# A change to a kernel

A Trainium2 kernel in raw Bass. Each change is traced through the code before it is run; then its result is given, and at the end why.

## The inputs

From the reference program:

~~~python
kernel_name = 'mk_xattn_seq_d4_seqx_r8_bc9e06'
~~~

The reference program's inputs, by name, type and shape:

~~~text
x: float32 [32, 64, 256]
ctx_2048: float32 [32, 64, 256]
mask_1x1xSxS2_fc1: float32 [1, 1, 64, 64]
mask_Bx1xSxS2_ff1: float32 [32, 1, 64, 64]
L0_xattn_w_qk: float32 [64, 64]
L0_xattn_w_v: float32 [64, 64]
L0_xattn_b_v: float32 [64]
L0_xattn_w_t: float32 [64, 64]
L0_xattn_b_t: float32 [64]
L1_xattn_ln1_s: float32 [256]
L1_xattn_ln1_b: float32 [256]
L1_xattn_w_qkv: float32 [256, 768]
L1_xattn_b_qkv: float32 [768]
L1_xattn_w_ao: float32 [256, 256]
L1_xattn_b_ao: float32 [256]
L1_xattn_ln2_s: float32 [256]
L1_xattn_ln2_b: float32 [256]
L1_xattn_w_q: float32 [256, 256]
L1_xattn_b_q: float32 [256]
L1_xattn_w_kv: float32 [256, 512]
L1_xattn_b_kv: float32 [512]
L1_xattn_w_co: float32 [256, 256]
L1_xattn_b_co: float32 [256]
L1_xattn_ln3_s: float32 [256]
L1_xattn_ln3_b: float32 [256]
L1_xattn_w1: float32 [256, 1024]
L1_xattn_b1: float32 [1024]
L1_xattn_w2: float32 [1024, 256]
L1_xattn_b2: float32 [256]
L2_xattn_ln1_s: float32 [256]
L2_xattn_ln1_b: float32 [256]
L2_xattn_w_qkv: float32 [256, 768]
L2_xattn_b_qkv: float32 [768]
L2_xattn_w_ao: float32 [256, 256]
L2_xattn_b_ao: float32 [256]
L2_xattn_ln2_s: float32 [256]
L2_xattn_ln2_b: float32 [256]
L2_xattn_w_q: float32 [256, 256]
L2_xattn_b_q: float32 [256]
L2_xattn_w_kv: float32 [256, 512]
L2_xattn_b_kv: float32 [512]
L2_xattn_w_co: float32 [256, 256]
L2_xattn_b_co: float32 [256]
L2_xattn_ln3_s: float32 [256]
L2_xattn_ln3_b: float32 [256]
L2_xattn_w1: float32 [256, 1024]
L2_xattn_b1: float32 [1024]
L2_xattn_w2: float32 [1024, 256]
L2_xattn_b2: float32 [256]
L3_xattn_ln1_w: float32 [256]
L3_xattn_ln1_b: float32 [256]
L3_xattn_ln2_w: float32 [256]
L3_xattn_ln2_b: float32 [256]
L3_xattn_maa_x: float32 [256]
L3_xattn_maa_w1: float32 [256, 160]
L3_xattn_maa_w2: float32 [5, 32, 256]
L3_xattn_maa_stack: float32 [5, 256]
L3_xattn_time_decay: float32 [256]
L3_xattn_decay_w1: float32 [256, 64]
L3_xattn_decay_w2: float32 [64, 256]
L3_xattn_faaaa: float32 [32, 8]
L3_xattn_Wr: float32 [256, 256]
L3_xattn_Wk: float32 [256, 256]
L3_xattn_Wv: float32 [256, 256]
L3_xattn_Wg: float32 [256, 256]
L3_xattn_Wo: float32 [256, 256]
L3_xattn_gn_w: float32 [256]
L3_xattn_gn_b: float32 [256]
L3_xattn_ffn_maa_k: float32 [256]
L3_xattn_ffn_maa_r: float32 [256]
L3_xattn_ffn_Wk: float32 [256, 256]
L3_xattn_ffn_Wr: float32 [256, 256]
L3_xattn_ffn_Wv: float32 [256, 256]
~~~

## The kernel

This version passes the check below. Parts that the changes do not touch are left out, as marked.

~~~python
from contextlib import ExitStack
import numpy as np
import concourse.bass as bass
from concourse import mybir
F32 = mybir.dt.float32
ALU = mybir.AluOpType
ACT = mybir.ActivationFunctionType
AX = mybir.AxisListType.X
P = 128
B, S, D = 32, 64, 256
T = B * S
NP = 4
GT = NP * P
GB = GT // S
NG = T // GT
NC = D // P
NH, HD = 16, 16
NPAIR = NH // 2
PF = 2 * HD
NR = P // PF
NPP = NPAIR // 2
VW = PF + 1
# ... lines 23 to 31 left out
def packed(**sets):
    cols, spans, at = {}, {}, 0
    for s, parts in sets.items():
# ... lines 35 to 40 left out
WL, WL_SETS, WL_COLS = packed(first=(("qk", 2 * D), ("v", D)), middle=(("ao", D), ("k2", D), ("v2", D), ("q2", D)),
# ... lines 42 to 45 left out
RL, RL_SETS, RL_COLS = packed(first=(("bv", D),), middle=(("bao", D), ("bv2", D), ("bco", D)), last=(("b2", D),))
WC = {}
_at = 0
for _n, _w in (("maa1", NMAA * RMAA), ("dec1", RDEC), ("r", D), ("k", D), ("v", D), ("g", D), ("o", D),
               ("fk", D), ("fr", D), ("fv", D)):
    WC[_n] = (_at, _at + _w)
    _at += _w
WC_COLS = _at
VC = {n: 2 * i for i, n in enumerate(("ln1_w", "ln1_b", "ln2_w", "ln2_b", "maa_x", "st0", "st1", "st2", "st3", "st4",
                                      "decay", "u", "gn_w", "gn_b", "fmk", "fmr"))}
VC_COLS = 2 * len(VC)
def build(nc, io):
    ctx = ExitStack()
    with ctx:
        def sb(name, *shape):
            return ctx.enter_context(nc.sbuf_tensor(name, [P, *shape], F32))
# ... lines 62 to 68 stand in the diff
                   "red": (RS, P), "head_ones": (P,), "head_mean": (P,)}
        size = lambda shape: int(np.prod(shape))
        area = sb("area", max(sum(map(size, sizes_b.values())), sum(map(size, sizes_c.values()))))
        weights = {"ident": sb("ident", P)}
        for sizes in (sizes_b, sizes_c):
            at = 0
            for n, shape in sizes.items():
                dims = " ".join("abcd"[:len(shape)])
                weights[n] = area[:, at:at + size(shape)].rearrange(f"p ({dims}) -> p {dims}", **dict(zip("abcd", shape)))
                at += size(shape)
        with ExitStack() as layer_ctx:
            def sb(name, *shape):
                return layer_ctx.enter_context(nc.sbuf_tensor(name, [P, *shape], F32))
            weights |= {
# ... lines 83 to 90 stand in the diff
    loads = [(w["vl"][:, vl], io["vl"][layer][:, vl]),
             (w["rl"][:, rl], io["rl"][layer:layer + 1, rl].broadcast_to([P, rl.stop - rl.start])),
             (w["wl"][:, :, wl], io["wl"][layer].rearrange("(c p) n -> p c n", p=P)[:, :, wl])]
    if s == "last":
        loads.append((w["w2"][:, :, :], io["w2"][layer].rearrange("(c p) n -> p c n", p=P)))
    return loads
def load_c_weights(w, io):
    return [(w["vc"], io["vc"]), (w["wc"], io["wc"].rearrange("(c p) n -> p c n", p=P)),
            (w["maa2a"], io["maa2"][0:P, :]), (w["maa2b"][0:RMAA, :], io["maa2"][P:NMAA * RMAA, :]),
# ... lines 100 to 114 stand in the diff
        att = sb("att", 2, 4, D)
# ... lines 116 to 306 stand in the diff
            return ctx.enter_context(nc.sbuf_tensor("b_" + name, [P, *shape], F32))
        def sem(name):
            return ctx.enter_context(nc.semaphore("b_" + name))
        def sems(n, name):
            return [sem(f"{name}{i + 1}") for i in range(n)]
        x_in, x_cur, x_mlp, x_out = sb("x_in", NP, D), sb("x_cur", NP, D), sb("x_mlp", NP, D), sb("x_out", NP, D)
        enc = sb("enc", NC, GT)
        raw_mask, cross_mul, cross_add = sb("raw_mask", GB, S), sb("cross_mul", GB, S), sb("cross_add", GB, S)
        self_mul, self_add = sb("self_mul", S), sb("self_add", S)
# ... lines 316 to 324 stand in the diff
        inv_sum, c_tok = sb("inv_sum", 2, NPAIR), sb("c_tok", 2, P)
        cT = sb("cT", 2, GT)
        pre, poly = sb("pre", 4, GT), sb("poly", 4, GT)
# ... lines 328 to 334 stand in the diff
        sc_ps, mul_ok, add_ok, max_ok, sub_ok, exp_ok = (sem(n) for n in ("sc_ps", "mul_ok", "add_ok", "max_ok", "sub_ok", "exp_ok"))
        pT_ps, pT_ok, v_sum_ps, inv_ok, tok_ok, c_ps, c_ok = (sem(n) for n in ("pT_ps", "pT_ok", "v_sum_ps", "inv_ok", "tok_ok", "c_ps", "c_ok"))
        o_ps, res_ok = sem("o_ps"), sem("res_ok")
        hid_ps, pre_ok, sq_ok, poly_ok, arg_ok, th_ok, g_ok = (sem(n) for n in ("hid_ps", "pre_ok", "sq_ok", "poly_ok", "arg_ok", "th_ok", "g_ok"))
        m_ps, out_ok = sem("m_ps"), sem("out_ok")
        rows = x_mid.rearrange("(g p q) d -> g q p d", p=NP, q=P)
        enc_cols = io["ctxT"].rearrange("(c p) (g t) -> g p c t", p=P, g=NG)
        mask_rows = io["cross_mask"].rearrange("(g b q) k -> g q b k", b=GB, q=S)
        def weight(n, c, a=0, b=None):
            lo, hi = WL[n]
            return w["wl"][:, c, lo + a:hi if b is None else lo + b]
        def vec(n, i, f=slice(0, P)):
            return w["vl"][f, VL[n][0] + i:VL[n][0] + i + 1]
        def row(n):
            return w["rl"][:, slice(*RL[n])]
        def tile(a, n, p):
            return (2 * n + a) * NP + p
        def after(engine, semaphore, count):
            if not (isinstance(count, int) and count == 0):
                engine.wait_ge(semaphore, count)
        SC, PT, CX, YB = 0, 2, 4, 6
        CT, OUT = CX, CX + 1
        V2_BANK = (YB, SC + 1)
        block = ctx.enter_context(nc.Block())
        @block.sync
        def _(sp):
            def one(view, group):
                return view[bass.ds(group, 1)].rearrange("g p c t -> (g p) c t")
# ... lines 363 to 365 left out
            def load_mask(n, src):
                sp.wait_ge(cmask_ok, 2 * n)
                for par in range(2):
                    sp.dma_start(raw_mask[par * S:(par + 1) * S, :, :], src).then_inc(ld_mask, 16)
            def load_x(n, src):
                sp.wait_ge(res_ok, tile(0, n, 0) - NP)
                sp.dma_start(x_in[:, :, :], src).then_inc(ld_x, 16)
            def store(n, dst):
                sp.wait_ge(out_ok, NP * n + 2 * NP)
                sp.dma_start(dst, x_out[:, :, :]).then_inc(stored, 16)
                sp.wait_ge(stored, 16 * n + 16)
                sp.sem_inc(out_free, 1)
            def reload(s):
                for dst, src in load_set(w, io, 1, s):
                    sp.dma_start(dst, src).then_inc(ld_set[s], 16)
            def mark_ready(s, layer):
                sp.wait_ge(ld_set[s], 16 * SETS[s] * (layer + 1))
                sp.sem_inc(ready[s], NG)
            sp.dma_start(x_in[:, :, :], rows[0]).then_inc(ld_x, 16)
# ... lines 385 to 387 left out
            sp.sem_inc(out_free, 1)
# ... lines 389 to 399 left out
            for done, count in ((q_ok, 4), (k_ok, 2), (v_ok, 2)):
                sp.wait_ge(done[0], count * NG)
            reload("first")
            load_x(n + 2, rows[0])
            store(n, rows[n])
            mark_ready("first", 1)
            n = NG - 1
            load_enc(n + 1, enc_cols[0])
            load_mask(n + 1, mask_rows[0])
            for done, count in ((q_ok, 4), (k_ok, 2), (v_ok, 2)):
                sp.wait_ge(done[1], count * NG)
            sp.wait_ge(bias_ok[1], NP * NG)
            reload("middle")
            mark_ready("middle", 1)
            load_x(n + 2, rows[1])
            store(n, rows[n])
            reload("last")
            mark_ready("last", 1)
            with sp.Fori(NG, TURNS - 2) as it:
                load_enc(it + 1, one(enc_cols, it - (NG - 1)))
                load_mask(it + 1, one(mask_rows, it - (NG - 1)))
                load_x(it + 2, one(rows, it - (NG - 2)))
                store(it, one(rows, it - NG))
            n = TURNS - 2
            load_enc(n + 1, enc_cols[NG - 1])
            load_mask(n + 1, mask_rows[NG - 1])
            store(n, rows[NG - 2])
            sp.wait_ge(v_sum_ps, tile(1, TURNS - 1, 0))
            for dst, src in load_c_weights(w, io):
                sp.dma_start(dst, src).then_inc(ld_c, 16)
            store(TURNS - 1, rows[NG - 1])
# ... lines 431 to 437 stand in the diff
                    x = (x_in, x_cur)[ln]
                    pool.tensor_tensor(x[:, p, :], x[:, p, :], row(("bao", "bco")[ln]), ALU.add).then_inc(bias_ok[ln], 1)
                else:
                    pool.wait_ge(res_ok, tile(1, n, p) + 1)
                    pool.wait_ge(out_ok, NP * n + NP)
                    pool.tensor_tensor(x_mlp[:, p, :], x_cur[:, p, :], row("b2"), ALU.add).then_inc(bias_ok[ln], 1)
            def add_mask(a, n, p):
                pool.wait_ge(mul_ok, tile(a, n, p) + 1)
                t = sc[:, p % 2, :, :, :]
                if a == 0:
                    m = self_add[:, :].unsqueeze(1).broadcast_to([P, 2 * NPAIR, S])
                    t = t.rearrange("q b i k -> q (b i) k")
                else:
                    m = cross_add[:, 2 * p:2 * p + 2, :].unsqueeze(2).broadcast_to([P, 2, NPAIR, S])
                pool.tensor_tensor(t, t, m, ALU.add).then_inc(add_ok, 1)
            def inv_std(a, n, p):
                pool.wait_ge(var_ok[1], tile(a, n, p) + 1)
                pool.tensor_tensor(rstd[:, p:p + 1], var[:, p:p + 1], minus_half[:, p:p + 1], ALU.pow).then_inc(rstd_ok[1], 1)
            def inv_std_first(n):
                pool.wait_ge(var_ok[0], NP * n + NP)
                pool.tensor_tensor(rstd[:, :], var[:, :], minus_half[:, :], ALU.pow).then_inc(rstd_ok[0], NP)
            def cube(n, j):
                pool.wait_ge(poly_ok, NJ * n + j + 1)
                pool.tensor_tensor(poly[:, j % 4, :], poly[:, j % 4, :], pre[:, j % 4, :], ALU.mult).then_inc(arg_ok, 1)
            def cross(n, nxt):
# ... lines 463 to 518 left out
        def _(pe):
            pe.wait_ge(ld_b, 16 * N_B_CONST)
            pe.wait_ge(zero_ok, N_ZERO)
# ... lines 522 to 541 left out
            def first_norm_T(n):
                if not isinstance(n, int):
                    pe.wait_ge(out_ok, NP * n)
# ... lines 545 to 585 left out
            def probs_T(a, n, p):
                pe.wait_ge(exp_ok, tile(a, n, p) + 1)
# ... lines 588 to 616 left out
            def third_norm_T(n, nxt):
# ... lines 618 to 620 left out
                else:
                    pe.wait_ge(out_ok, NP * n + NP)
# ... lines 623 to 632 left out
            def mlp_out(n, p):
                if p == 0:
                    pe.wait_ge(sq_ok, NJ * n + NJ - 1)
                elif p >= 2:
                    pe.wait_ge(out_ok, NP * n + NP + p - 1)
# ... lines 638 to 643 left out
            def cross(n, nxt):
# ... lines 645 to 724 left out
        def _(act):
            act.wait_ge(ld_b, 16 * N_B_CONST)
            act.wait_ge(zero_ok, N_ZERO)
# ... lines 728 to 733 left out
            def queries(a, n, c):
                act.wait_ge(q_ps[a], 2 * n + c + 1)
                for par in range(2):
                    act.activation(qM[a][:, c, :, par, :], ps[:, (YB, PT)[a] + c, :].rearrange("f (b q) -> f b q", q=S), ACT.Identity,
                                   bias=vec(("bq", "bq2")[a], 2 * c + par), scale=w["parity"][:, par:par + 1]).then_inc(q_ok[a], 1)
            def keys(a, n, c):
                act.wait_ge(k_ps[a], 2 * n + c + 1)
                for r in range(NR):
                    f = slice(r * PF, (r + 1) * PF)
                    op = act.activation(kB[a][f, c, :, r, :], ps[f, YB + c, :].rearrange("f (b k) -> f b k", k=S), ACT.Identity,
                                        bias=vec(("bk", "bk2")[a], c, f))
                op.then_inc(k_ok[a], 1)
            def exps(a, n, p):
                act.wait_ge(sub_ok, tile(a, n, p) + 1)
                t = sc[:, p % 2, :, :, :].rearrange("q b i k -> q (b i k)")
                act.activation(t, t, ACT.Exp).then_inc(exp_ok, 1)
            def copy_pT(a, n, p):
                for b in range(2):
                    act.wait_ge(pT_ps, 2 * tile(a, n, p) + b + 1)
                    act.activation(pT[:, b, :, :].rearrange("k i q -> k (i q)"), ps[:, PT + b, :], ACT.Copy).then_inc(pT_ok, 1)
            def copy_cT(a, n, p):
                act.wait_ge(c_ps, tile(a, n, p) + 1)
                act.activation(cT[:, :, p * P:(p + 1) * P].rearrange("f h (b q) -> f b h q", b=2),
                               ps[:, CT, 0:D].rearrange("f (b h q) -> f b h q", b=2, h=2), ACT.Copy).then_inc(c_ok, 1)
            def pre_square(n, j):
# ... lines 759 to 761 left out
                act.activation(pre[:, j % 4, :], ps[:, YB + j % 2, :], ACT.Identity, bias=vec("b1", j)).then_inc(pre_ok, 1)
                act.activation(poly[:, j % 4, :], ps[:, YB + j % 2, :], ACT.Square, bias=vec("b1", j)).then_inc(sq_ok, 1)
# ... lines 764 to 767 left out
            def cross(n, nxt):
# ... lines 769 to 830 left out
                    tanh(last, 6)
                    tanh(last, 7)
                norm_out(1, n)
                queries(1, n, 0)
                queries(1, n, 1)
            norm_out(0, 0)
            act.wait_ge(ready["middle"], 1)
            queries(0, 0, 0)
            queries(0, 0, 1)
            for a in range(2):
                for c in range(2):
                    keys(a, 0, c)
            self_attention(0, None)
            with act.Fori(0, TURNS - 1) as it:
                cross(it, it + 1)
                self_attention(it + 1, it)
# ... lines 847 to 860 stand in the diff
            dve.tensor_scalar(self_mul[:, :], w["self_mask"][:, :], HD ** -0.5, None, ALU.mult).then_inc(smask_ok, 1)
            dve.tensor_scalar(self_add[:, :], w["self_mask"][:, :], 10000.0, -10000.0, ALU.mult, ALU.add).then_inc(smask_ok, 1)
            dve.wait_ge(smask_ok, 2)
            def stats(s, count, src, tiles):
                for p in tiles:
                    dve.bn_stats(bn[:, p, :], src[:, p, :]).then_inc(bn_ok[s], 1)
                dve.wait_ge(bn_ok[s], count + tiles[-1] + 1)
                dve.memset(gate_mark[:, :], 0.0)
                for p in tiles:
                    dve.bn_aggr(mv[:, p, :], bn[:, p, :]).then_inc(mv_ok[s], 1)
                for p in tiles:
                    dve.wait_ge(mv_ok[s], count + p + 1)
                    dve.tensor_scalar(var[:, p:p + 1], mv[:, p, 1:2], EPS, None, ALU.add).then_inc(var_ok[s], 1)
            def norm(s, count, src, p):
                dve.wait_ge(rstd_ok[s], count + p + 1)
                dve.tensor_scalar(xc[:, p, :], src[:, p, :], mv[:, p, 0:1], rstd[:, p:p + 1], ALU.subtract, ALU.mult).then_inc(xc_ok[s], 1)
            def first_norm(n):
                dve.wait_ge(ld_x, 16 * n + 16)
                stats(0, NP * n, x_in, range(NP))
                if not isinstance(n, int):
                    dve.wait_ge(ln_ps[1], n)
                for p in range(NP):
                    norm(0, NP * n, x_in, p)
            def values(a, n, half):
                dve.wait_ge(v_ps[a], 2 * n + half + 1)
                for odd in range(2):
                    h = slice(odd * S, (odd + 1) * S)
                    r = row(("bv", "bv2")[a])[h, odd * P:(odd + 1) * P]
                    op = dve.tensor_tensor(vP[a][h, 4 * half:4 * half + 4, :, odd * VW:odd * VW + PF],
                                           ps[h, (YB + half, V2_BANK[half])[a], :].rearrange("k (b i e) -> k b i e", b=4, e=PF),
                                           r.rearrange("k (i e) -> k i e", e=PF).unsqueeze(1).broadcast_to([S, 4, NPP, PF]), ALU.add)
                op.then_inc(v_ok[a], 1)
            def cross_masks(n):
                dve.wait_ge(ld_mask, 32 * n + 32)
                dve.tensor_scalar(cross_mul[:, :, :], raw_mask[:, :, :], HD ** -0.5, None, ALU.mult).then_inc(cmask_ok, 1)
                dve.tensor_scalar(cross_add[:, :, :], raw_mask[:, :, :], 10000.0, -10000.0, ALU.mult, ALU.add).then_inc(cmask_ok, 1)
                dve.wait_ge(cmask_ok, 2 * n + 2)
            def mask(a, n, p):
                dve.wait_ge(sc_ps, tile(a, n, p) + 1)
                if a == 0:
                    dve.tensor_tensor(sc[:, p % 2, :, :, :].rearrange("q b i k -> q (b i) k"),
                                      ps[:, SC:SC + 2, :].rearrange("q b (i k) -> q (b i) k", k=S),
                                      self_mul[:, :].unsqueeze(1).broadcast_to([P, 2 * NPAIR, S]), ALU.mult).then_inc(mul_ok, 1)
                else:
                    dve.tensor_tensor(sc[:, p % 2, :, :, :], ps[:, SC:SC + 2, :].rearrange("q b (i k) -> q b i k", k=S),
                                      cross_mul[:, 2 * p:2 * p + 2, :].unsqueeze(2).broadcast_to([P, 2, NPAIR, S]),
                                      ALU.mult).then_inc(mul_ok, 1)
            def subtract_max(a, n, p):
                dve.wait_ge(add_ok, tile(a, n, p) + 1)
                t = sc[:, p % 2, :, :, :].rearrange("q b i k -> q (b i) k")
                dve.tensor_reduce(neg_max[:, p % 2, :], t, AX, ALU.max, negate=True).then_inc(max_ok, 1)
                dve.wait_ge(max_ok, tile(a, n, p) + 1)
                dve.tensor_tensor(t, t, neg_max[:, p % 2, :].unsqueeze(2).broadcast_to([P, 2 * NPAIR, S]), ALU.add).then_inc(sub_ok, 1)
            def normalize(a, n, p):
                dve.wait_ge(v_sum_ps, tile(a, n, p) + 1)
                pairs = ps[:, CX:CX + 2, 0:NPAIR * VW].rearrange("q b (i v) -> q b i v", v=VW)
                dve.reciprocal(inv_sum[:, :, :], pairs[:, :, :, PF:VW].rearrange("q b i v -> q b (i v)")).then_inc(inv_ok, 1)
                dve.wait_ge(inv_ok, tile(a, n, p) + 1)
# ... lines 919 to 924 left out
            def residual(a, n, p):
# ... lines 926 to 929 left out
                dve.tensor_tensor(x_cur[:, p, :], ps[:, OUT, 0:D], (x_in, x_cur)[a][:, p, :], ALU.add).then_inc(res_ok, 1)
# ... lines 931 to 934 left out
            def cubic(n, j):
                dve.wait_ge(sq_ok, NJ * n + j + 1)
                t = poly[:, j % 4, :]
                dve.tensor_scalar(t, t, 0.044715, 1.0, ALU.mult, ALU.add).then_inc(poly_ok, 1)
            def gelu(n, j):
                dve.wait_ge(th_ok, NJ * n + j + 1)
                dve.scalar_tensor_tensor(act_g[:, j, :], poly[:, j % 4, :], 1.0, pre[:, j % 4, :], ALU.add, ALU.mult).then_inc(g_ok, 1)
            def result(n, p):
                if p == 0:
                    dve.wait_ge(out_free, n + 1)
                dve.wait_ge(m_ps, NP * n + p + 1)
                dve.wait_ge(bias_ok[2], NP * n + p + 1)
                dve.scalar_tensor_tensor(x_out[:, p, :], ps[:, YB + p % 2, 0:D], 0.5, x_mlp[:, p, :], ALU.mult, ALU.add).then_inc(out_ok, 1)
            def cross(n, nxt):
# ... lines 949 to 1047 left out
def phase_c(nc, io, ps, w, x_mid, ld_c):
    ctx = ExitStack()
    with ctx:
        def sb(name, *shape):
            return ctx.enter_context(nc.sbuf_tensor("c_" + name, [P, *shape], F32))
        def sem(name):
            return ctx.enter_context(nc.semaphore("c_" + name))
# ... lines 1055 to 1058 left out
        x_in, x_cur, x_out = sb("x_in", NP, D), sb("x_cur", NP, D), sb("x_out", NP, D)
# ... lines 1060 to 1062 left out
        minus_half, eps = sb("minus_half", NP), sb("eps", 1)
# ... lines 1064 to 1073 left out
        ruk, att, sqr, nrm = sb("ruk", NC, GT), sb("att", NC, GT), sb("sqr", NC, GT), sb("nrm", NC, GT)
        gn_var, gn_rstd = sb("gn_var", NC, GT), sb("gn_rstd", NC, GT)
        oT = sb("oT", NC, GT)
        relu, kk, rr, ff = sb("relu", NC, GT), sb("kk", NC, GT), sb("rr", NP, D), sb("ff", 2, D)
        ld_x, ld_s, stored, out_free = sem("ld_x"), sem("ld_s"), sem("stored"), sem("out_free")
        const_ok = sem("const_ok")
        bn_ok, mv_ok, var_ok, rstd_ok, xc_ok, ln_ps, xn_ok = (sem(n) for n in ("bn_ok", "mv_ok", "var_ok", "rstd_ok", "xc_ok", "ln_ps", "xn_ok"))
        state_ok, sx_ok, xx_ok, maa_ps, maa_ok = (sem(n) for n in ("state_ok", "sx_ok", "xx_ok", "maa_ps", "maa_ok"))
        mix_ps, mix_ok, x5_ok, proj_ps = (sem(n) for n in ("mix_ps", "mix_ok", "x5_ok", "proj_ps"))
        dec_ok, dexp_ok, decay_ok, k_ok, v_ok, r_ok, th_ok, gg_ok = (sem(n) for n in ("dec_ok", "dexp_ok", "decay_ok", "k_ok", "v_ok", "r_ok", "th_ok", "gg_ok"))
        ruk_ok, ruk_ps, vb_ps, kv_ok, st_ok, rs_ok, red_ps, bonus_ok, att_ok = (sem(n) for n in ("ruk_ok", "ruk_ps", "vb_ps", "kv_ok", "st_ok", "rs_ok", "red_ps", "bonus_ok", "att_ok"))
        mean_ps, dm_ok, sqr_ok, var_ps, gvar_ok, grstd_ok, nrm_ok, gn_ok, o_ok = (sem(n) for n in ("mean_ps", "dm_ok", "sqr_ok", "var_ps", "gvar_ok", "grstd_ok", "nrm_ok", "gn_ok", "o_ok"))
        o_ps, res_ok, ff_in_ok, kk_ps, relu_ok, kk_ok, rr_ps, rr_ok, ff_ps, ff_ok, out_ok = (sem(n) for n in ("o_ps", "res_ok", "ff_in_ok", "kk_ps", "relu_ok", "kk_ok", "rr_ps", "rr_ok", "ff_ps", "ff_ok", "out_ok"))
        rows = x_mid.rearrange("(g p q) d -> g q p d", p=NP, q=P)
# ... lines 1088 to 1095 left out
        LN, MAA, MIX, PROJ, VB, RED, MEAN, VAR, OUT, KK, RR, FF = 0, 2, 4, 0, 4, 6, 1, 4, 6, 2, 4, 6
# ... lines 1097 to 1099 left out
        def _(sp):
            def store(it):
                sp.wait_ge(out_ok, NP * it + NP)
                sp.dma_start(out_rows[bass.ds(it, 1)].rearrange("g q p d -> (g q) p d"), x_out[:, :, :]).then_inc(stored, 16)
                sp.wait_ge(stored, 16 * it + 16)
                sp.sem_inc(out_free, 1)
            def flat(ap):
                return ap.rearrange("q a b -> q (a b)") if len(ap.shape) == 3 else ap.rearrange("q a b c -> q (a b c)")
            sp.dma_start(x_in[:, :, :], rows[0]).then_inc(ld_x, 16)
            sp.dma_start(flat(s0[:, :, :]), io["s0"][0]).then_inc(ld_s, 16)
            sp.dma_start(flat(prev[:, :, :, :]), io["prev"][0]).then_inc(ld_s, 16)
            sp.sem_inc(out_free, 1)
            with sp.Fori(0, NG - 1) as it:
                sp.wait_ge(state_ok, 3 * it + 3)
                sp.dma_start(flat(s0[:, :, :]), io["s0"][bass.ds(it + 1, 1)].rearrange("g q n -> (g q) n")).then_inc(ld_s, 16)
                sp.dma_start(flat(prev[:, :, :, :]), io["prev"][bass.ds(it + 1, 1)].rearrange("g q n -> (g q) n")).then_inc(ld_s, 16)
                sp.wait_ge(res_ok, NP * it + NP)
                sp.dma_start(x_in[:, :, :], rows[bass.ds(it + 1, 1)].rearrange("g q p d -> (g q) p d")).then_inc(ld_x, 16)
# ... lines 1118 to 1140 left out
        def _(pe):
            pe.wait_ge(ld_c, 16 * N_C_CONST)
            with pe.Fori(0, NG) as it:
# ... lines 1144 to 1168 left out
                def project(n, name, m0):
                    pe.wait_ge(x5_ok, NMAA * NC * it + n * NC + NC)
                    for c in range(NC):
                        bank_free(m0 + c)
                        for k in range(NC):
                            mm = pe.matmul(ps[:, PROJ + (m0 + c) % 4, :], weight(name, k, c * P, (c + 1) * P), x5[:, n % 2, k, :],
                                           start=(k == 0), stop=(k == NC - 1))
                        mm.then_inc(proj_ps, 1)
# ... lines 1177 to 1411 left out
def kernel(**inputs):
# ... lines 1413 to 1470 left out
    same = (i // RS) == (j // RS)
# ... lines 1472 to 1476 left out
    arrays, io = {}, {}
    for name, v in lay.items():
        arrays["in_" + name] = np.ascontiguousarray(v, dtype=f4)
        io[name] = nc.dram_tensor("in_" + name, v.shape, mb.dt.float32, kind="ExternalInput").ap()
    io["out"] = nc.dram_tensor("out_x", (T, D), mb.dt.float32, kind="ExternalOutput").ap()
# ... lines 1482 to 1484 left out
~~~

## The check

Each version is built for the chip and then run in the instruction-level simulator with its race detector on. The run must end, and the outputs must be finite and agree with the reference within bounds. A version can fail by a data race, a semaphore race, a deadlock, NaN or inf, wrong values, a read of memory that it has not written, or a refusal by the build. The simulator fills memory that was never written with NaN and refuses most reads of bytes that still belong to an earlier tile.

## Change 1, to the kernel above

~~~diff
--- before.py
+++ after.py
@@ -62,7 +62,7 @@
         ps = ctx.enter_context(nc.psum_tensor("ps", [P, 8, 512], F32))
         x_mid = nc.dram_tensor("x_mid", [T, D], F32, kind="Internal").ap()
         sem = lambda n: ctx.enter_context(nc.semaphore(n))
-        ld_b, ld_c = sem("ld_b"), sem("ld_c")
+        ld_b, ld_c, zero_ok = sem("ld_b"), sem("ld_c"), sem("zero_ok")
         ld_set = {s: sem("ld_" + s) for s in SETS}
         sizes_b = {"self_q": (NC, GB, 2, S), "self_k": (NC, GB, NR, S), "self_v": (GB, NPP, 2 * VW)}
         sizes_c = {"wc": (NC, WC_COLS), "maa2a": (D,), "maa2b": (D,), "dec2": (D,), "vc": (VC_COLS,), "sel": (RS, P),
@@ -83,8 +83,9 @@
                 "wl": sb("wl", NC, WL_COLS), "w2": sb("w2", NJ, D), "vl": sb("vl", VL_COLS), "rl": sb("rl", RL_COLS),
                 "self_mask": sb("self_mask", S), "parity": sb("parity", 2),
             }
-            phase_a(nc, io, ps, weights, x_mid, ld_b, ld_set)
-            phase_b(nc, io, ps, weights, x_mid, ld_b, ld_c, ld_set)
+            weights |= {"cross" + n[4:]: sb("cross" + n[4:], *shape) for n, shape in sizes_b.items()}
+            phase_a(nc, io, ps, weights, x_mid, ld_b, ld_set, zero_ok)
+            phase_b(nc, io, ps, weights, x_mid, ld_b, ld_c, ld_set, zero_ok)
         phase_c(nc, io, ps, weights, x_mid, ld_c)
 def load_set(w, io, layer, s):
     wl, vl, rl = (slice(*spans[s]) for spans in (WL_SETS, VL_SETS, RL_SETS))
@@ -100,15 +101,18 @@
             (w["dec2"][0:RDEC, :], io["dec2"]), (w["sel"], io["sel"]), (w["red"], io["red"]),
             (w["head_ones"], io["head_ones"]), (w["head_mean"], io["head_mean"])]
 N_B_CONST = 4
-N_ZERO = 9
+N_ZERO = 8
 N_C_CONST = 9
-def phase_a(nc, io, ps, w, x_mid, ld_b, ld_set):
+def phase_a(nc, io, ps, w, x_mid, ld_b, ld_set, zero_ok):
     ctx = ExitStack()
     with ctx:
         def sb(name, *shape):
             return ctx.enter_context(nc.sbuf_tensor("a_" + name, [P, *shape], F32))
         def sem(name):
             return ctx.enter_context(nc.semaphore("a_" + name))
+        TILES = NG * NP
+        LEAD = 3
+        OUT_CREDIT = 2
         x_in, y_in, x_keep, x_out = (sb(n, NP, D) for n in ("x_in", "y_in", "x_keep", "x_out"))
         w0, bv, bt = sb("w0", 3, P), sb("bv", P), sb("bt", 1)
         qk = sb("qk", 2, 2, D)
@@ -116,191 +120,186 @@
         neg_max, row_sum, row_inv = sb("neg_max", NP, 4), sb("row_sum", NP, 4), sb("row_inv", NP, 4)
         xv_b, xv_n = sb("xv_b", 2, D), sb("xv_n", 2, D)
         col_inv, diff, gate = sb("col_inv", 2, D), sb("diff", 2, D), sb("gate", 2, D)
-        ld_w, ld_xy, stored, out_free = sem("ld_w"), sem("ld_xy"), sem("stored"), sem("out_free")
+        ld_w, stored, out_free = sem("ld_w"), sem("stored"), sem("out_free")
+        ld_xy = [sem(f"ld_xy{p}") for p in range(NP)]
         proj_ps, qk_ok, xv_ps, xvb_ok, xvn_ok = sem("proj_ps"), sem("qk_ok"), sem("xv_ps"), sem("xvb_ok"), sem("xvn_ok")
         en_ps, max_ok, exp_ok, inv_ok = sem("en_ps"), sem("max_ok"), sem("exp_ok"), sem("inv_ok")
         xr_ps, eps_ok, col_ok, xrn_ok, diff_ok = (sem("xr_ps"), sem("eps_ok"), sem("col_ok"), sem("xrn_ok"),
                                                   sem("diff_ok"))
         t_ps, gate_ok, keep_ok, out_ok = sem("t_ps"), sem("gate_ok"), sem("keep_ok"), sem("out_ok")
-        x_rows = io["x"].rearrange("(g p q) d -> g q p d", p=NP, q=P)
-        y_rows = io["ctx"].rearrange("(g p q) d -> g q p d", p=NP, q=P)
-        o_rows = x_mid.rearrange("(g p q) d -> g q p d", p=NP, q=P)
+        x_rows = io["x"].rearrange("(t q) d -> t q d", q=P)
+        y_rows = io["ctx"].rearrange("(t q) d -> t q d", q=P)
+        o_rows = x_mid.rearrange("(t q) d -> t q d", q=P)
         EN, PROJ, TPS, XV, XR = 0, 4, 5, 6, 7
+        def after(engine, semaphore, count):
+            if not (isinstance(count, int) and count <= 0):
+                engine.wait_ge(semaphore, count)
+        def run(engine, stages):
+            def step(t, p, fixed):
+                for ahead, stage in stages:
+                    if not fixed or 0 <= t + ahead < TILES:
+                        stage(t + ahead, (p + ahead) % NP)
+            for t in range(-LEAD, 0):
+                step(t, t % NP, True)
+            with engine.Fori(0, NG - 1) as it:
+                for p in range(NP):
+                    step(NP * it + p, p, False)
+            for t in range(TILES - NP, TILES):
+                step(t, t % NP, True)
         block = ctx.enter_context(nc.Block())
         @block.sync
         def _(sp):
+            def load(t, p):
+                x, y = ((x_rows[t], y_rows[t]) if isinstance(t, int) else
+                        (rows[bass.ds(t, 1)].rearrange("t q d -> (t q) d") for rows in (x_rows, y_rows)))
+                sp.dma_start(x_in[:, p, :], x).then_inc(ld_xy[p], 16)
+                sp.dma_start(y_in[:, p, :], y).then_inc(ld_xy[p], 16)
+            def reload(t, p):
+                sp.wait_ge(xv_ps, t - NP + 1)
+                sp.wait_ge(keep_ok, t - NP + 1)
+                load(t, p)
+            def store(t, p):
+                sp.wait_ge(out_ok, OUT_CREDIT + t + 1)
+                dst = o_rows[t] if isinstance(t, int) else o_rows[bass.ds(t, 1)].rearrange("t q d -> (t q) d")
+                sp.dma_start(dst, x_out[:, p, :]).then_inc(stored, 16)
+                sp.wait_ge(stored, 16 * t + 16)
+                sp.sem_inc(out_free, 1)
+            sp.sem_inc(out_free, NP)
             sp.dma_start(w0[:, :, :], io["w0"]).then_inc(ld_w, 16)
-            sp.dma_start(x_in[:, :, :], x_rows[0]).then_inc(ld_xy, 16)
-            sp.dma_start(y_in[:, :, :], y_rows[0]).then_inc(ld_xy, 16)
-            sp.dma_start(bv[:, :], io["bv0"].broadcast_to([P, P])).then_inc(ld_w, 16)
-            sp.dma_start(bt[:, :], io["bt0"]).then_inc(ld_w, 16)
+            for t in range(NP):
+                load(t, t)
+                if t == 0:
+                    sp.dma_start(bv[:, :], io["bv0"].broadcast_to([P, P])).then_inc(ld_w, 16)
+                    sp.dma_start(bt[:, :], io["bt0"]).then_inc(ld_w, 16)
             for s in SETS:
                 for dst, src in load_set(w, io, 0, s):
                     sp.dma_start(dst, src).then_inc(ld_set[s], 16)
-            sp.sem_inc(out_free, 1)
             with sp.Fori(0, NG - 1) as it:
-                sp.wait_ge(xv_ps, NP * it + NP)
-                sp.wait_ge(keep_ok, NP * it + NP)
-                sp.dma_start(x_in[:, :, :], x_rows[bass.ds(it + 1, 1)].rearrange("g q p d -> (g q) p d")).then_inc(ld_xy, 16)
-                sp.dma_start(y_in[:, :, :], y_rows[bass.ds(it + 1, 1)].rearrange("g q p d -> (g q) p d")).then_inc(ld_xy, 16)
-                sp.wait_ge(out_ok, NP * it + NP)
-                sp.dma_start(o_rows[bass.ds(it, 1)].rearrange("g q p d -> (g q) p d"), x_out[:, :, :]).then_inc(stored, 16)
-                sp.wait_ge(stored, 16 * it + 16)
-                sp.sem_inc(out_free, 1)
-            sp.wait_ge(out_ok, NP * NG)
-            sp.dma_start(o_rows[NG - 1], x_out[:, :, :]).then_inc(stored, 16)
-            sp.wait_ge(stored, 16 * NG)
+                for p in range(NP):
+                    reload(NP * it + NP + p, p)
+                    store(NP * it + p, p)
+            for t in range(TILES - NP, TILES):
+                store(t, t % NP)
         @block.gpsimd
         def _(pool):
             pool.dma_start(w["ident"][:, :], io["ident"]).then_inc(ld_b, 16)
             pool.dma_start(w["self_mask"][0:S, :], io["self_mask"]).then_inc(ld_b, 16)
             pool.dma_start(w["self_mask"][S:P, :], io["self_mask"]).then_inc(ld_b, 16)
             pool.dma_start(w["parity"][:, :], io["parity"]).then_inc(ld_b, 16)
-            with pool.Fori(0, NG) as it:
-                pool.wait_ge(out_free, it + 1)
-                for p in range(NP):
-                    pool.wait_ge(gate_ok, NP * it + p + 1)
-                    pool.tensor_tensor(x_out[:, p, :], x_keep[:, p, :], gate[:, p % 2, :], ALU.add).then_inc(out_ok, 1)
+            pool.memset(x_out[:, :, 0:1], 0.0).then_inc(out_ok, OUT_CREDIT)
+            for a in ("self", "cross"):
+                pool.memset(w[a + "_k"][:, :, :, :, :], 0.0).then_inc(zero_ok, 1)
+                pool.memset(w[a + "_v"][:, :, :, :], 0.0).then_inc(zero_ok, 1)
+            pool.wait_ge(zero_ok, 4)
+            for a in ("self", "cross"):
+                for odd in range(2):
+                    pool.memset(w[a + "_v"][odd * S:(odd + 1) * S, :, :, odd * VW + PF:odd * VW + VW], 1.0).then_inc(zero_ok, 1)
+            pool.wait_ge(zero_ok, N_ZERO)
+            def add(t, p):
+                pool.wait_ge(gate_ok, t + 1)
+                pool.wait_ge(out_free, t + 1)
+                pool.tensor_tensor(x_out[:, p, :], x_keep[:, p, :], gate[:, p % 2, :], ALU.add).then_inc(out_ok, 1)
+            run(pool, ((0, add),))
         @block.tensor
         def _(pe):
             pe.wait_ge(ld_w, 16 * 3)
-            with pe.Fori(0, NG) as it:
-                pe.wait_ge(ld_xy, 32 * it + 32)
-                def project(p):
-                    if p >= 1:
-                        pe.wait_ge(qk_ok, NP * it + p)
-                    pe.matmul(ps[:, PROJ, 0:D], w0[:, 0, :], y_in[:, p, :], start=True, stop=True)
-                    pe.matmul(ps[:, PROJ, D:2 * D], w0[:, 0, :], x_in[:, p, :], start=True, stop=True).then_inc(proj_ps, 1)
-                    if p >= 1:
-                        pe.wait_ge(xvb_ok, NP * it + p)
+            def project(t, p):
+                pe.wait_ge(ld_xy[p], 32 // NP * (t - p) + 32)
+                after(pe, qk_ok, t)
+                pe.matmul(ps[:, PROJ, 0:D], w0[:, 0, :], y_in[:, p, :], start=True, stop=True)
+                pe.matmul(ps[:, PROJ, D:2 * D], w0[:, 0, :], x_in[:, p, :], start=True, stop=True).then_inc(proj_ps, 1)
+                after(pe, xvb_ok, t)
+                for j in range(2):
+                    mm = pe.matmul(ps[:, XV, j * P:(j + 1) * P], x_in[:, p, j * P:(j + 1) * P], w0[:, 1, :],
+                                   start=True, stop=True)
+                mm.then_inc(xv_ps, 1)
+            def energy(t, p):
+                pe.wait_ge(qk_ok, t + 1)
+                after(pe, exp_ok, t - 1)
+                for j in range(2):
+                    for b in range(2):
+                        h = slice(b * S, (b + 1) * S)
+                        mm = pe.matmul(ps[:, EN + 2 * (p % 2) + b, j * D:(j + 1) * D],
+                                       qk[h, p % 2, 0, j * P:(j + 1) * P], qk[h, p % 2, 1, :], start=True, stop=True)
+                mm.then_inc(en_ps, 1)
+            def read_out(t, p):
+                pe.wait_ge(exp_ok, t + 1)
+                pe.wait_ge(xvn_ok, t + 1)
+                after(pe, xrn_ok, t)
+                for b in range(2):
                     for j in range(2):
-                        mm = pe.matmul(ps[:, XV, j * P:(j + 1) * P], x_in[:, p, j * P:(j + 1) * P], w0[:, 1, :],
-                                       start=True, stop=True)
-                    mm.then_inc(xv_ps, 1)
-                def energy(p):
-                    pe.wait_ge(qk_ok, NP * it + p + 1)
-                    if p >= 2:
-                        pe.wait_ge(exp_ok, NP * it + p - 1)
+                        pe.matmul(ps[b * S:(b + 1) * S, XR, 0:D], xv_n[:, p % 2, (2 * b + j) * S:(2 * b + j + 1) * S],
+                                  att[:, p % 2, 2 * b + j, :], start=(j == 0), stop=(j == 1))
+                for b in range(2):
                     for j in range(2):
-                        for b in range(2):
-                            h = slice(b * S, (b + 1) * S)
-                            mm = pe.matmul(ps[:, EN + 2 * (p % 2) + b, j * D:(j + 1) * D],
-                                           qk[h, p % 2, 0, j * P:(j + 1) * P], qk[h, p % 2, 1, :], start=True, stop=True)
-                    mm.then_inc(en_ps, 1)
-                def read_out(p):
-                    pe.wait_ge(exp_ok, NP * it + p + 1)
-                    pe.wait_ge(xvn_ok, NP * it + p + 1)
-                    if p >= 1:
-                        pe.wait_ge(xrn_ok, NP * it + p)
-                    for b in range(2):
-                        for j in range(2):
-                            pe.matmul(ps[b * S:(b + 1) * S, XR, 0:D], xv_n[:, p % 2, (2 * b + j) * S:(2 * b + j + 1) * S],
-                                      att[:, p % 2, 2 * b + j, :], start=(j == 0), stop=(j == 1))
-                    for b in range(2):
-                        for j in range(2):
-                            mm = pe.matmul(ps[b * S:(b + 1) * S, XR, D:2 * D],
-                                           row_inv[:, p, 2 * b + j:2 * b + j + 1].broadcast_to([P, S]),
-                                           att[:, p % 2, 2 * b + j, :], start=(j == 0), stop=(j == 1))
-                    mm.then_inc(xr_ps, 1)
-                def mix_out(p):
-                    pe.wait_ge(diff_ok, NP * it + p + 1)
-                    if p >= 1:
-                        pe.wait_ge(gate_ok, NP * it + p)
-                    pe.matmul(ps[:, TPS, 0:D], w0[:, 2, :], diff[:, p % 2, :], start=True, stop=True).then_inc(t_ps, 1)
-                project(0)
-                project(1)
-                energy(0)
-                for p in range(NP):
-                    if p + 2 < NP:
-                        project(p + 2)
-                    if p + 1 < NP:
-                        energy(p + 1)
-                    read_out(p)
-                    if p >= 1:
-                        mix_out(p - 1)
-                mix_out(NP - 1)
+                        mm = pe.matmul(ps[b * S:(b + 1) * S, XR, D:2 * D],
+                                       row_inv[:, p, 2 * b + j:2 * b + j + 1].broadcast_to([P, S]),
+                                       att[:, p % 2, 2 * b + j, :], start=(j == 0), stop=(j == 1))
+                mm.then_inc(xr_ps, 1)
+            def mix_out(t, p):
+                pe.wait_ge(diff_ok, t + 1)
+                after(pe, gate_ok, t)
+                pe.matmul(ps[:, TPS, 0:D], w0[:, 2, :], diff[:, p % 2, :], start=True, stop=True).then_inc(t_ps, 1)
+            run(pe, ((3, project), (2, energy), (1, read_out), (0, mix_out)))
         @block.scalar
         def _(act):
             act.wait_ge(ld_w, 16 * 3)
-            with act.Fori(0, NG) as it:
-                def copy_qk(p):
-                    act.wait_ge(proj_ps, NP * it + p + 1)
-                    if p >= 2:
-                        act.wait_ge(en_ps, NP * it + p - 1)
-                    act.activation(qk[:, p % 2, :, :].rearrange("q a d -> q (a d)"), ps[:, PROJ, :], ACT.Copy).then_inc(qk_ok, 1)
-                def exps(p):
-                    act.wait_ge(max_ok, NP * it + p + 1)
-                    if p >= 2:
-                        act.wait_ge(xr_ps, NP * it + p - 1)
-                    for i in range(4):
-                        a = act.activation(att[:, p % 2, i, :], ps[:, EN + 2 * (p % 2) + i // 2, (i % 2) * D:(i % 2 + 1) * D],
-                                           ACT.Exp, bias=neg_max[:, p, i:i + 1], accum_out=row_sum[:, p, i:i + 1])
-                    a.then_inc(exp_ok, 1)
-                def relu(p):
-                    act.wait_ge(t_ps, NP * it + p + 1)
-                    if p >= 2:
-                        act.wait_ge(out_ok, NP * it + p - 1)
-                    act.activation(gate[:, p % 2, :], ps[:, TPS, 0:D], ACT.Relu, bias=bt[:, 0:1]).then_inc(gate_ok, 1)
-                act.wait_ge(ld_xy, 32 * it + 32)
-                act.wait_ge(out_free, it + 1)
-                act.activation(x_keep[:, :, :], x_in[:, :, :], ACT.Copy).then_inc(keep_ok, NP)
-                copy_qk(0)
-                copy_qk(1)
-                for p in range(NP):
-                    exps(p)
-                    if p + 2 < NP:
-                        copy_qk(p + 2)
-                    if p >= 2:
-                        relu(p - 2)
-                relu(NP - 2)
-                relu(NP - 1)
+            def copy_qk(t, p):
+                act.wait_ge(proj_ps, t + 1)
+                after(act, en_ps, t - 1)
+                act.activation(qk[:, p % 2, :, :].rearrange("q a d -> q (a d)"), ps[:, PROJ, :], ACT.Copy).then_inc(qk_ok, 1)
+            def keep(t, p):
+                after(act, out_ok, OUT_CREDIT + t - NP + 1)
+                act.activation(x_keep[:, p, :], x_in[:, p, :], ACT.Copy).then_inc(keep_ok, 1)
+            def exps(t, p):
+                act.wait_ge(max_ok, t + 1)
+                after(act, xr_ps, t - 1)
+                for i in range(4):
+                    a = act.activation(att[:, p % 2, i, :], ps[:, EN + 2 * (p % 2) + i // 2, (i % 2) * D:(i % 2 + 1) * D],
+                                       ACT.Exp, bias=neg_max[:, p, i:i + 1], accum_out=row_sum[:, p, i:i + 1])
+                a.then_inc(exp_ok, 1)
+            def relu(t, p):
+                act.wait_ge(t_ps, t + 1)
+                act.wait_ge(out_ok, OUT_CREDIT + t - 1)
+                act.activation(gate[:, p % 2, :], ps[:, TPS, 0:D], ACT.Relu, bias=bt[:, 0:1]).then_inc(gate_ok, 1)
+            run(act, ((3, copy_qk), (2, exps), (0, relu), (3, keep)))
         @block.vector
         def _(dve):
             dve.wait_ge(ld_w, 16 * 3)
-            with dve.Fori(0, NG) as it:
-                def row_max(p):
-                    dve.wait_ge(en_ps, NP * it + p + 1)
-                    dve.tensor_reduce(neg_max[:, p, :],
-                                      ps[:, EN + 2 * (p % 2):EN + 2 * (p % 2) + 2, :].rearrange("q e (j m) -> q (e j) m", j=2),
-                                      AX, ALU.max, negate=True).then_inc(max_ok, 1)
-                def values(p):
-                    dve.wait_ge(xv_ps, NP * it + p + 1)
-                    dve.tensor_tensor(xv_b[:, p % 2, :].rearrange("q (j c) -> q j c", j=2),
-                                      ps[:, XV, 0:D].rearrange("q (j c) -> q j c", j=2),
-                                      bv[:, :].unsqueeze(1).broadcast_to([P, 2, P]), ALU.add).then_inc(xvb_ok, 1)
-                def scale_values(p):
-                    dve.wait_ge(exp_ok, NP * it + p + 1)
-                    dve.reciprocal(row_inv[:, p, :], row_sum[:, p, :]).then_inc(inv_ok, 1)
-                    dve.wait_ge(inv_ok, NP * it + p + 1)
-                    dve.wait_ge(xvb_ok, NP * it + p + 1)
-                    if p >= 2:
-                        dve.wait_ge(xr_ps, NP * it + p - 1)
-                    dve.tensor_tensor(xv_n[:, p % 2, :].rearrange("q (b j c) -> q b j c", b=2, j=2),
-                                      xv_b[:, p % 2, :].rearrange("q (j b c) -> q b j c", b=2, j=2),
-                                      row_inv[:, p, :].rearrange("q (b j) -> q b j", b=2).unsqueeze(3).broadcast_to([P, 2, 2, S]),
-                                      ALU.mult).then_inc(xvn_ok, 1)
-                def difference(p):
-                    dve.wait_ge(xr_ps, NP * it + p + 1)
-                    dve.tensor_scalar(col_inv[:, p % 2, :], ps[:, XR, D:2 * D], 1e-7, None, ALU.add).then_inc(eps_ok, 1)
-                    dve.wait_ge(eps_ok, NP * it + p + 1)
-                    dve.reciprocal(col_inv[:, p % 2, :], col_inv[:, p % 2, :]).then_inc(col_ok, 1)
-                    dve.wait_ge(col_ok, NP * it + p + 1)
-                    if p >= 2:
-                        dve.wait_ge(t_ps, NP * it + p - 1)
-                    dve.tensor_tensor(diff[:, p % 2, :], ps[:, XR, 0:D], col_inv[:, p % 2, :], ALU.mult).then_inc(xrn_ok, 1)
-                    dve.wait_ge(xrn_ok, NP * it + p + 1)
-                    dve.wait_ge(keep_ok, NP * it + p + 1)
-                    dve.tensor_tensor(diff[:, p % 2, :], x_keep[:, p, :], diff[:, p % 2, :], ALU.subtract).then_inc(diff_ok, 1)
-                values(0)
-                for p in range(NP):
-                    row_max(p)
-                    scale_values(p)
-                    if p + 1 < NP:
-                        values(p + 1)
-                    if p >= 1:
-                        difference(p - 1)
-                difference(NP - 1)
-def phase_b(nc, io, ps, w, x_mid, ld_b, ld_c, ld_set):
+            def row_max(t, p):
+                dve.wait_ge(en_ps, t + 1)
+                dve.tensor_reduce(neg_max[:, p, :],
+                                  ps[:, EN + 2 * (p % 2):EN + 2 * (p % 2) + 2, :].rearrange("q e (j m) -> q (e j) m", j=2),
+                                  AX, ALU.max, negate=True).then_inc(max_ok, 1)
+            def values(t, p):
+                dve.wait_ge(xv_ps, t + 1)
+                after(dve, xvn_ok, t - 1)
+                dve.tensor_tensor(xv_b[:, p % 2, :].rearrange("q (j c) -> q j c", j=2),
+                                  ps[:, XV, 0:D].rearrange("q (j c) -> q j c", j=2),
+                                  bv[:, :].unsqueeze(1).broadcast_to([P, 2, P]), ALU.add).then_inc(xvb_ok, 1)
+            def scale_values(t, p):
+                dve.wait_ge(exp_ok, t + 1)
+                dve.reciprocal(row_inv[:, p, :], row_sum[:, p, :]).then_inc(inv_ok, 1)
+                dve.wait_ge(inv_ok, t + 1)
+                dve.wait_ge(xvb_ok, t + 1)
+                after(dve, xr_ps, t - 1)
+                dve.tensor_tensor(xv_n[:, p % 2, :].rearrange("q (b j c) -> q b j c", b=2, j=2),
+                                  xv_b[:, p % 2, :].rearrange("q (j b c) -> q b j c", b=2, j=2),
+                                  row_inv[:, p, :].rearrange("q (b j) -> q b j", b=2).unsqueeze(3).broadcast_to([P, 2, 2, S]),
+                                  ALU.mult).then_inc(xvn_ok, 1)
+            def difference(t, p):
+                dve.wait_ge(xr_ps, t + 1)
+                dve.tensor_scalar(col_inv[:, p % 2, :], ps[:, XR, D:2 * D], 1e-7, None, ALU.add).then_inc(eps_ok, 1)
+                dve.wait_ge(eps_ok, t + 1)
+                dve.reciprocal(col_inv[:, p % 2, :], col_inv[:, p % 2, :]).then_inc(col_ok, 1)
+                dve.wait_ge(col_ok, t + 1)
+                after(dve, t_ps, t - 1)
+                dve.tensor_tensor(diff[:, p % 2, :], ps[:, XR, 0:D], col_inv[:, p % 2, :], ALU.mult).then_inc(xrn_ok, 1)
+                dve.wait_ge(xrn_ok, t + 1)
+                dve.wait_ge(keep_ok, t + 1)
+                dve.tensor_tensor(diff[:, p % 2, :], x_keep[:, p, :], diff[:, p % 2, :], ALU.subtract).then_inc(diff_ok, 1)
+            run(dve, ((3, values), (2, row_max), (1, difference), (2, scale_values)))
+def phase_b(nc, io, ps, w, x_mid, ld_b, ld_c, ld_set, zero_ok):
     ctx = ExitStack()
     with ctx:
         def sb(name, *shape):
@@ -316,9 +315,7 @@
         bn, mv, var, rstd, xc = sb("bn", NP, 6), sb("mv", NP, 2), sb("var", NP), sb("rstd", NP), sb("xc", NP, D)
         minus_half, gate_mark = sb("minus_half", NP), sb("gate_mark", 1)
         hT = sb("hT", NC, GT)
-        qM = [w["self_q"], sb("cross_q", NC, GB, 2, S)]
-        kB = [w["self_k"], sb("cross_k", NC, GB, NR, S)]
-        vP = [w["self_v"], sb("cross_v", GB, NPP, 2 * VW)]
+        qM, kB, vP = ([w[a + n] for a in ("self", "cross")] for n in ("_q", "_k", "_v"))
         sc = sb("sc", 2, 2, NPAIR, S)
         neg_max = sb("neg_max", 2, 2 * NPAIR)
         pT = sb("pT", 2, NPP, P)
@@ -328,7 +325,7 @@
         act_g = sb("act_g", NJ, GT)
         ld_x, ld_enc, ld_mask, stored, out_free = (sem(n) for n in ("ld_x", "ld_enc", "ld_mask", "stored", "out_free"))
         ready = {n: sem("ready_" + n) for n in SETS}
-        zero_ok, smask_ok, cmask_ok = sem("zero_ok"), sem("smask_ok"), sem("cmask_ok")
+        const_ok, smask_ok, cmask_ok = sem("const_ok"), sem("smask_ok"), sem("cmask_ok")
         q_ps, q_ok, k_ps, k_ok, v_ps, v_ok = (sems(2, n) for n in ("q_ps", "q_ok", "k_ps", "k_ok", "v_ps", "v_ok"))
         bn_ok, mv_ok, var_ok, rstd_ok, xc_ok = (sems(2, n) for n in ("bn_ok", "mv_ok", "var_ok", "rstd_ok", "xc_ok"))
         ln_ps, h_ok, bias_ok = sems(3, "ln_ps"), sems(3, "h_ok"), sems(3, "bias_ok")
@@ -431,7 +428,7 @@
         @block.gpsimd
         def _(pool):
             pool.wait_ge(smask_ok, 2)
-            pool.wait_ge(zero_ok, N_ZERO)
+            pool.wait_ge(const_ok, 1)
             def add_bias(ln, n, p):
                 if ln < 2:
                     pool.wait_ge(xc_ok[ln], NP * n + p + 1 if ln == 0 else tile(0, n, p) + 1)
@@ -847,14 +844,7 @@
             cross(TURNS - 1, None)
         @block.vector
         def _(dve):
-            for a in range(2):
-                dve.memset(kB[a][:, :, :, :, :], 0.0).then_inc(zero_ok, 1)
-                dve.memset(vP[a][:, :, :, :], 0.0).then_inc(zero_ok, 1)
-            dve.wait_ge(zero_ok, 4)
-            for a in range(2):
-                for odd in range(2):
-                    dve.memset(vP[a][odd * S:(odd + 1) * S, :, :, odd * VW + PF:odd * VW + VW], 1.0).then_inc(zero_ok, 1)
-            dve.memset(minus_half[:, :], -0.5).then_inc(zero_ok, 1)
+            dve.memset(minus_half[:, :], -0.5).then_inc(const_ok, 1)
             dve.memset(inv_sum[:, :, :], 0.0).then_inc(out_ok, NP)
             dve.wait_ge(zero_ok, N_ZERO)
             dve.wait_ge(ld_b, 16 * N_B_CONST)
~~~

### Trace

1. Hunks in order.
- `zero_ok` moves to `build` and is shared by phases a and b.
- `cross_q/k/v` are allocated in `layer_ctx`, so they are live during phase a.
- `N_ZERO` goes from 9 to 8. New constants: `TILES`=16, `LEAD`=3, `OUT_CREDIT`=2.
- `ld_xy` becomes four semaphores, the row views become per tile, and `after` and `run` are new.
- sp: per-tile load, reload and store; `out_free` starts at 4.
- pool: a memset of `x_out[:, :, 0:1]` adds 2 to `out_ok`; the k/v memsets move here.
- pe, act, dve: stages are pipelined through `run`; `keep` is per tile.
- Phase b: buffers come from `w`; `const_ok` covers `minus_half`.

2. `run` coverage. The prologue runs steps -3..-1, the loop steps 0..11, the tail steps 12..15. A stage with ahead 3 covers tiles 0..2, 3..14, then 15 at step 12. Ahead 2 covers 0..1, 2..13, 14..15. Each tile is handled once. Python's `t % NP` gives slot (t+ahead)%4.

3. Can a register count be negative? The lowest in-loop values are: project t=3; energy t=2, `t - 1`=1; read_out t=1; mix_out t=0, `gate_ok`≥0; difference t=1, `t_ps`≥0; keep t=3, 2+3-4+1=2; relu t=0, 1. None is negative. `32 // NP * (t - p) + 32` is 8·(t-p)+32. For tile 5, p=1, that is 64, which is two loads of 32 on `ld_xy[1]`. The reload of tile t waits on `xv_ps`≥t-3, which follows the pe wait on the previous count, so the counts on `ld_xy[p]` do not mix.

4. Zero counts. There are four zero memsets plus four ones memsets, 8 = `N_ZERO`. `pool.wait_ge(zero_ok, 4)` orders zeros before ones. pe, act and dve in phase b wait for 8. `minus_half` is read by pool behind `const_ok`≥1. `self_*` lies in `area`, which phase c weights overwrite only after `v_sum_ps` in phase b. All targets are SBUF, which is legal for GpSimd.

5. Deadlock check of the start.
- pe order: P0 | P1 E0 | P2 E1 R0 | P3 E2 R1 M0.
- act order: cq0 k0 | cq1 ex0 k1 | cq2 ex1 k2 | cq3 ex2 relu0 k3.
- dve order: v0 | v1 rm0 sv0 | v2 rm1 d0 sv1 | v3 rm2 d1 sv2.
- P1 needs cq0 and v0. E0 needs cq0. cq1 needs P1. ex0 needs rm0, which needs E0. v2 needs `xvn_ok`≥1 (sv0), which is earlier on dve. R0 needs ex0 and sv0. d0 needs R0 and k0. sv1 needs ex1 and `xr_ps`≥0, which is skipped. All are met.

6. Steady step s.
- P(s+3) needs the load, cq(s+2) and v(s+2), all from step s-1.
- E(s+2) needs ex(s), and R(s+1) needs sv(s+1) and d(s), all earlier.
- cq(s+3) needs E(s+1). ex(s+2) needs rm(s+2) and R(s). relu(s) needs M(s) and `out_ok`≥s+1, which is add(s-2). keep(s+3) needs `out_ok`≥s+2, which is add(s-1).
- sp order is reload(t+4), store(t). Reload(t+4) needs P(t) and keep(t), issued at step t-3. It sits behind store(t-1), which needs add(t-1), relu(t-1) and M(t-1).
- P(t+4) is at pe step t+1, after M(t-1) at step t-1, so no cycle forms.
- add(t) needs `out_free`≥t+1 = 4 + stores, so store(t-4) must be done. Store 15 waits `out_ok`≥18 = 2+16. The run ends.

7. `x_in` read by `keep`. The old `act.wait_ge(ld_xy, ...)` is gone. cq(t) precedes keep(t) on act and waits `proj_ps`≥t+1. That increment follows the pe wait on `ld_xy[p]`, so the load is ordered before the read. Reload waits `keep_ok` and `xv_ps`. `y_in` is read by the first matmul of project, and the Trainium skill page "PSUM — Partial Sum Buffer" states that matmuls complete in program order. Closed.

8. `x_keep` overwrite. keep(t) waits for add(t-4). d(t-4) precedes M, relu and add of that tile by semaphores. For t=0..2 the counts are -1, 0, 1 on first-use slots. Both readers are covered.

9. PSUM banks.
- PROJ is guarded by `qk_ok`≥t, and XV by `xvb_ok`≥t.
- EN is guarded by `exp_ok`≥t-1; row_max precedes exps through `max_ok`.
- XR is guarded by `xrn_ok`≥t, and TPS by `gate_ok`≥t.
- Each bank has one non-PE reader at a time.

10. SBUF write-after-read.
- `qk` has `en_ps`≥t-1, `att` and `xv_n` have `xr_ps`≥t-1, `xv_b` has the new `xvn_ok`≥t-1, and `diff` has `t_ps`≥t-1.
- `col_inv` slot: d(t-2) waited on its own `xrn_ok` after the read.
- `neg_max[p]` at tile t: E(t) waited for ex(t-2), which is later than ex(t-4).
- `row_sum[p]`: ex(t) waits for R(t-2), which follows sv(t-2).
- `row_inv[p]`: sv(t) waits for ex(t), which follows R(t-2).
- `gate`: covered by add(t-2).

11. The pool memset of `x_out[:, :, 0:1]` against add(0), which writes the same bytes on the same engine. add(0) waits `gate_ok`≥1. relu(0) waited `out_ok`≥1, which only the memset can supply at that point. `pool.wait_ge(zero_ok, ...)` also stands between. The data is ordered.

12. Is the `out_ok` wait itself sound? The memset raises `out_ok` from 0 to 2 in a single increment.
- relu(0) waits for `OUT_CREDIT + 0 - 1` = 1, and keep(2) waits 2+2-4+1 = 1 > 0, so that wait is issued too. The value 1 is never held by the semaphore.
- Only the one increment can meet either wait, since add(0) depends on relu(0), which follows keep(2).
- A printed precedent for waits inside one increment exists: `then_inc(rstd_ok[0], NP)` is met by `norm` waits at `count + p + 1`, and the old `then_inc(keep_ok, NP)` was met by per-tile waits. The deciding fact is the single possible source.
- `sp.sem_inc(out_free, NP)` with waits at 1..4: later increments follow store(0), which follows add(0). The wait of add(1) at 2 could see 4 or 5, and the initial 4 already meets it. That increment is first in sp's order.

13. `stored`: each store is waited to 16t+16 before the next is issued, so one store is in flight at a time. `ld_w` is waited only at the full 48.

14. Space. Phase a gains `cross_*`: 2·8·2·64 + 2·8·4·64 + 8·4·66 = 8256 floats, 33,024 bytes. Phase b held these bytes already. Phase a's own buffers come to 4096+2048+1024+2560+about 560 floats, near 41 KiB. Phase b's printed buffers exceed that, so phase a stays below phase b and the peak is unchanged.

15. Phase boundary. pool waits `zero_ok`≥8 before its loop, and the semaphore lives in the outer context and is not cleared in the printed lines. The final sp wait, `stored`≥256, covers `x_mid` before phase b's sp reads it.

16. Weighing. No unordered access, no cycle and no count mismatch was found. The riskiest new access is `keep` reading `x_in[:, p, :]` with no load wait of its own, closed by `act.wait_ge(proj_ps, t + 1)` in the preceding `copy_qk`. Next are the waits at value 1 on `out_ok`, met only by the memset. The forecast is a pass.

Verdict before the run: it passes the check (chance of passing: 77 in 100).

### Result

The version passed the check.

## Why change 1 passed

A near version failed with a data race:

~~~text
RaceCondition: Serialization hazard (Pool instruction with Q7 core 0 writing SBUF partitions 64-79 then Pool instruction with Q7 core 4 writing SBUF partitions 64-79): the earlier instruction is Pool instruction #17 and engine Pool is only synchronized with Pool instructions through #13 when the current instruction issues; two Q7 cores both reading, or both writing, the same 16 SBUF partitions at the same time can corrupt data and hang the Pool engine (seen on trn2 hardware). Make the Pool engine wait for the earlier instruction's completion before it issues the current one.
Earlier instruction:
[cut]
~~~

From that version to this one:

~~~diff
--- before.py
+++ after.py
@@ -195,4 +195,5 @@
                 for odd in range(2):
                     pool.memset(w[a + "_v"][odd * S:(odd + 1) * S, :, :, odd * VW + PF:odd * VW + VW], 1.0).then_inc(zero_ok, 1)
+            pool.wait_ge(zero_ok, N_ZERO)
             def add(t, p):
                 pool.wait_ge(gate_ok, t + 1)
~~~

The fragile place is the Pool queue in phase a, which now mixes half-partition and full-partition writes. The rule comes from the message: two Q7 cores writing the same 16 SBUF partitions at once can corrupt data and hang Pool, so Pool must wait for the earlier instruction to complete.

Cores count from the operand's start partition. For `odd` = 1 the ones memset on `w[a + "_v"][odd * S:(odd + 1) * S, ...]` starts at 64, so core 0 writes partitions 64-79. `add` writes `x_out[:, p, :]` from partition 0, so core 4 writes 64-79. The tensors differ but the partitions coincide.

In the near version Pool was synchronized through #13 and the earlier instruction was #17. That fits `pool.wait_ge(zero_ok, 4)` followed by four ones memsets. #17 is likely the last `cross_v` memset, and the later instruction is likely the first `add`. The waits of `add` on `gate_ok` and `out_free` do not depend on the ones memsets.

`pool.wait_ge(zero_ok, N_ZERO)` closes this: 4 + 4 = 8 increments complete before any `add` issues. The wait at 4 does the same between zeros and ones. Before the change these memsets ran on `dve`, and Pool's phase a compute was only full-partition adds.

On a chip. No chip run of this version is shown, and a pass in the simulator leaves that open.

The trace in hindsight. One figure is slightly off: phase a's own buffers in step 14 sum to 10,289 floats, 41,156 bytes, which is about 40 KiB and not 41 KiB. The trace never examined the risk that the near version exposes. Steps 11 and 15 mention Pool's `zero_ok` wait, but step 11 treats it as a spare guard for the `x_out` memset against add(0), and step 4 checks counts, the order of zeros before ones and engine legality, but not the Q7 cores. Step 16 ranked `keep` as the riskiest access. Steps 5 to 10 carried the forecast, and their counts hold on recount, as do the 8256 floats of step 14. Step 12 leaned partly on precedent; the pass settles its `out_ok` doubt for the simulator.

To carry over. When memsets or other writes on a partition sub-range move onto Pool, work out which Q7 core serves each 16 partitions from the operand's start partition. Check that a completion wait stands before the next Pool instruction that writes those partitions from another core, even in a different tensor.
